# A change to a kernel

A Trainium2 kernel in raw Bass. Each change is traced through the code before it is run; then its result is given, and at the end why.

## The inputs

The reference program's inputs, by name, type and shape:

~~~text
x: float32 [2, 256, 128]
ctx_1024: float32 [2, 512, 128]
mask_BxS2_bf1: bool [2, 512]
mask_BxS2_bk0: bool [2, 512]
L0_attn_Wq: float32 [128, 128]
L0_attn_Aq: float32 [128, 8]
L0_attn_Bq: float32 [8, 128]
L0_attn_Wk: float32 [128, 128]
L0_attn_Ak: float32 [128, 8]
L0_attn_Bk: float32 [8, 128]
L0_attn_Wv: float32 [128, 128]
L0_attn_Av: float32 [128, 8]
L0_attn_Bv: float32 [8, 128]
L0_attn_Wp: float32 [128, 128]
L0_xattn_ln1_s: float32 [128]
L0_xattn_ln1_b: float32 [128]
L0_xattn_lnc_s: float32 [128]
L0_xattn_lnc_b: float32 [128]
L0_xattn_Wq: float32 [128, 1024]
L0_xattn_Wkv: float32 [128, 2048]
L0_xattn_null_kv: float32 [2, 64]
L0_xattn_Wo: float32 [1024, 128]
L0_xattn_lno_s: float32 [128]
L0_xattn_lno_b: float32 [128]
L0_ffn_gate_w: float32 [8, 128]
L0_ffn_balance_bias: float32 [8]
L0_ffn_w1: float32 [8, 256, 128]
L0_ffn_w2: float32 [8, 128, 256]
L1_attn_Wq: float32 [128, 128]
L1_attn_bq: float32 [128]
L1_attn_Wk: float32 [128, 128]
L1_attn_bk: float32 [128]
L1_attn_Wv: float32 [128, 128]
L1_attn_bv: float32 [128]
L1_attn_Wo: float32 [128, 128]
L1_attn_bo: float32 [128]
L1_xattn_Wq: float32 [128, 128]
L1_xattn_bq: float32 [128]
L1_xattn_Wk: float32 [128, 128]
L1_xattn_bk: float32 [128]
L1_xattn_Wv: float32 [128, 128]
L1_xattn_bv: float32 [128]
L1_xattn_Wo: float32 [128, 128]
L1_xattn_bo: float32 [128]
L1_ffn_gate_w: float32 [64, 128]
L1_ffn_gate_b: float32 [64]
L1_ffn_w1: float32 [64, 88, 128]
L1_ffn_w2: float32 [64, 128, 88]
L1_ffn_w3: float32 [64, 88, 128]
L1_ffn_ws1: float32 [176, 128]
L1_ffn_ws2: float32 [128, 176]
L1_ffn_ws3: float32 [176, 128]
~~~

## The kernel

This version passes the check below. Parts that the changes do not touch are left out, as marked.

~~~python
from contextlib import ExitStack
import numpy as np
import concourse.bass as bass
from concourse import mybir
P = 128
B, T, S2 = 2, 256, 512
N = B * T
NT = N // P
H = 16
DH = P // H
XC = 8
XD = 64
E0, F0, K0 = 8, 256, 2
E1, F1, K1, CAP = 64, 88, 6, 64
W = 64
PAD = T + W
EPS_POST, EPS_X = 1e-5, 1e-6
BIG = 1e30
BLK = 384
F32, F16, BF16, U8 = mybir.dt.float32, mybir.dt.float16, mybir.dt.bfloat16, mybir.dt.uint8
ALU = mybir.AluOpType
ACT = mybir.ActivationFunctionType
AX = mybir.AxisListType.X
ds = bass.ds
COLS = ["ln1_s", "ln1_b", "lnc_s", "lnc_b", "a1_bq", "a1_bk", "a1_bv", "x1_bq", "x1_bk", "x1_bv"]
ROWS = ["lno_s", "lno_b", "a1_bo", "x1_bo"]
C_ID, C_HM, C_SL, C_REL, C_WIN, C_NH, C_HALF, C_LT = 0, 128, 144, 160, 544, 1056, 1312, 1314
C_ALL = C_LT + E0 * E0
G_CUM, G_ONE, G_ID, G_SLOT = 0, 128, 640, 768
G_ALL = G_SLOT + E1 * CAP
V_UP, PR_UP = 64.0, 2048.0
# ... lines 32 to 47 left out
    g = np.zeros((P, G_ALL), np.float16)
    g[:, G_CUM:G_CUM + P] = p[:, None] <= j[None]
    g[:, G_ONE:G_ONE + 512] = 1
    g[:, G_ID:G_ID + P] = np.eye(P)
    g[:, G_SLOT:G_SLOT + E1 * CAP] = np.arange(E1 * CAP)[None] // E1 + 1
    return c, g
def decoder(nc, x, ctx, mask_x0, mask_x1, consts, halfs, cols, rows, gate_rows, lora, w_a0, w_x0, wo_x0, null_kv,
            gate0, w_e0, w_a1, w_x1, gate1, w13_e1, w2_e1, ws13, ws2, out):
    with ExitStack() as stack:
        def sb(name, shape, dt=F32):
            return stack.enter_context(nc.sbuf_tensor(name, shape, dt))
        def sem(name):
            return stack.enter_context(nc.semaphore(name))
        ps = stack.enter_context(nc.psum_tensor("ps", [P, 8, 512], F32))
        PT_BANK, O_BANK, Y_BANK = 4, 6, 7
# ... lines 63 to 74 left out
        nkv = sb("nkv", [P, 2])
        wo_all = sb("wo_all", [P, H, P])
# ... lines 77 to 81 left out
        RING = 4
# ... lines 83 to 86 left out
        X = sb("X", [P, NT, P])
        XB = sb("XB", [P, NT, P])
        R = sb("R", [P, NT, P])
        XT = sb("XT", [P, N])
        XN = sb("XN", [P, NT, P])
        XTP = sb("XTP", [P, B, PAD])
        C = sb("C", [P, 8, P])
        CN = sb("CN", [P, 8, P])
        CNT = sb("CNT", [P, B * S2])
        CT = sb("CT", [P, N])
        QT = sb("QT", [P, N])
        KT = sb("KT", [P, B * PAD])
        V = sb("V", [P, 8, P])
        OT = sb("OT", [P, N])
        Kh = sb("Kh", [P, 2, B * PAD])
        VM = P + 16
        Vh = sb("Vh", [P, 2, 8, VM])
        region = sb("region", [P, 8192])
        def part_of(buffer, first, **sizes):
            names = " ".join(sizes)
            width = int(np.prod(list(sizes.values())))
            return buffer[:, first:first + width].rearrange(f"p ({names}) -> p {names}", **sizes)
        NS = part_of(region, 0, i=2, c=1024)
        PR = part_of(region, 2048, i=2, c=1024)
        PTS = part_of(region, 4096, i=2, c=1024)
        NM = sb("NM", [P, 2, 4])
        MN = sb("MN", [P, 2, 4])
        RS = sb("RS", [P, 2, 4])
        RI = sb("RI", [P, 2, 4])
# ... lines 116 to 120 left out
        ve = sb("ve", [P, 4])
        rstd = sb("rstd", [P, 4])
        negpad = sb("negpad", [P, B, S2])
        negrel = sb("negrel", [P, B, BLK])
        zh = sb("zh", [P, P], F16)
        region2 = sb("region2", [P, 5120])
        QC = part_of(region2, 0, i=2, c=N)
        KC = part_of(region2, 1024, i=2, c=B * S2)
        VC = region2[:, 3072:5120].bitcast(F16).rearrange("p (i t h two d) -> p i t h two d", i=2, t=8, h=2, two=2)
        PRH, PRL = (region[:, 6144 + 1024 * k:7168 + 1024 * k].bitcast(F16).rearrange("p (i c) -> p i c", i=2)
                    for k in range(2))
        PTH, PTL = (region[:, 4096 + 1024 * k:5120 + 1024 * k].bitcast(F16).rearrange("p (i c) -> p i c", i=2)
                    for k in range(2))
        PT16 = ps[:, PT_BANK:PT_BANK + 2, :].bitcast(F16)
        OC = sb("OC", [P, 2, 2, N])
        nk2 = sb("nk2", [P, 2])
        nv16 = part_of(region, 6144, a=H, b=H)
        nvo = sb("nvo", [H, P])
        SN = sb("SN", [P, 2, NT, 2])
        DN = sb("DN", [P, 2, 2])
        PN = sb("PN", [P, 2, 2])
        TS = sb("TS", [P, 2, 2])
        PNN = sb("PNN", [P, NT, H])
        PNT = sb("PNT", [H, N])
        Z0 = sb("Z0", [P, NT, E0])
# ... lines 146 to 157 left out
        MC = sb("MC", [P, B])
        MVB = sb("MVB", [P, B])
# ... lines 160 to 163 left out
        MX = sb("MX", [P, NT])
        NMX = sb("NMX", [P, NT])
        SX = sb("SX", [P, NT])
        EX = part_of(CNf, 0, t=NT, e=E1)
        SC = part_of(CNf, 256, t=NT, e=E1)
        SB = part_of(CNf, 512, t=NT, e=E1)
        T8 = sb("T8", [P, NT, 8])
        GTM = part_of(CNf, 768, t=NT, e=E1)
        EQM = part_of(npf, 0, t=NT, e=E1)
        LEAD = E1 // 2
        SCAN = sb("SCAN", [P, 2, NT, LEAD + E1])
        ROOM = sb("ROOM", [P, NT])
        SEL = part_of(npf, 256, t=NT, e=E1)
        SELh = sb("SELh", [P, NT, E1], F16)
        WT = part_of(npf, 512, t=NT, e=E1)
        XH = sb("XH", [P, NT, P], F16)
        XL = sb("XL", [P, NT, P], F16)
        QS = sb("QS", [P, NT, E1], F16)
        PH = region[:].bitcast(F16).rearrange("p (t s e) -> p t s e", t=NT, s=CAP)
        XBT = part_of(region2, 0, e=E1, s=CAP)
        e0f = e0w[:].rearrange("p e k f -> p (e k f)")
        ZG = part_of(e0f[0:F1, :], 0, k=2, n=N)
        ZH = part_of(e0f[0:F1, :], 1024, k=2, n=N)
        PM = part_of(e0f, 2048, i=2, n=N)
        GG = sb("GG", [F1, 2, 2 * CAP])
        HG = sb("HG", [F1, 2, 2 * CAP])
        PW = sb("PW", [P, 2, NT, 2 * CAP])
        YS = sb("YS", [P, 2, P])
# ... lines 192 to 211 left out
        turned = sem("turned")
# ... lines 213 to 269 left out
            nvo_ps = sem("x0_nvo_ps")
            nvo = sem("x0_nvo")
# ... lines 272 to 286 left out
        SEL_DONE = 19
        LAST = 3
        def run_steps(eng, steps, step, before=4, unroll=2):
            for t in range(before):
                step(t, t % 2)
            with eng.Fori(before // unroll, steps // unroll) as i:
                for k in range(unroll):
                    step(unroll * i + k, k % 2)
            for t in range(steps, steps + LAST):
                step(t, t % 2)
        def run_pairs(eng, pair):
            for t in range(RING):
                pair(t, t)
            with eng.Fori(1, PAIRS // RING) as i:
                for r in range(RING):
                    pair(RING * i + r, r)
            for t in range(PAIRS, PAIRS + 2):
                pair(t, t % RING)
        def known(t):
            return isinstance(t, int)
# ... lines 307 to 315 left out
        pads = sem("pads")
# ... lines 317 to 345 left out
        PAIRS = E1 // 2
        block = stack.enter_context(nc.Block())
        @block.sync
        def _(sp):
            sp.dma_start(X[:], x.rearrange("(t p) d -> p t d", p=P)).then_inc(ld.x, 16)
            sp.dma_start(cs[:], consts).then_inc(ld.consts, 16)
            sp.dma_start(lora_sb[:], lora).then_inc(ld.lora, 16)
            sp.dma_start(wa0[:], w_a0).then_inc(ld.w_a0, 16)
            sp.dma_start(C[:], ctx.rearrange("(t p) d -> p t d", p=P)).then_inc(ld.ctx, 16)
            sp.dma_start(vec[:], cols).then_inc(ld.vectors, 16)
            sp.dma_start(row[:], rows.broadcast_to([P, len(ROWS), P])).then_inc(ld.vectors, 16)
            sp.dma_start(grow[:], gate_rows.broadcast_to([P, E0 + E1])).then_inc(ld.vectors, 16)
            sp.dma_start(mask_words[:, 0], mask_x0.broadcast_to([P, B, S2 // 4])).then_inc(ld.mask, 16)
            sp.dma_start(mask_words[:, 1], mask_x1.broadcast_to([P, B, S2 // 4])).then_inc(ld.mask, 16)
            sp.dma_start(hs[:], halfs).then_inc(ld.halfs, 16)
            sp.dma_start(wo_all[:], wo_x0).then_inc(ld.wo_all, 16)
            sp.dma_start(g0w[:], gate0).then_inc(ld.gate0, 16)
            sp.dma_start(e0w[:], w_e0).then_inc(ld.w_e0, 16)
            sp.dma_start(wa1[:], w_a1).then_inc(ld.w_a1, 16)
            sp.dma_start(wx1[:], w_x1).then_inc(ld.late, 16)
            sp.dma_start(g1w[:], gate1).then_inc(ld.late, 16)
            sp.dma_start(ws13_sb[:], ws13).then_inc(ld.late, 16)
            sp.dma_start(ws2_sb[:], ws2).then_inc(ld.late, 16)
            sp.dma_start(nkv[:], null_kv).then_inc(ld.nkv, 16)
            sp.dma_start(x0ring[:, 0], w_x0[0]).then_inc(x0.w_even, 16)
            sp.dma_start(x0ring[:, 1], w_x0[1]).then_inc(x0.w_odd, 16)
            with sp.Fori(1, XC // 2) as i:
                for k, arrived in ((0, x0.w_even), (1, x0.w_odd)):
                    sp.wait_ge(x0.v_ps, 2 * i + k - 1)
                    sp.dma_start(x0ring[:, k], w_x0[ds(2 * i + k, 1)].rearrange("a p k d -> (a p) k d")).then_inc(arrived, 16)
            ring_full = (e1.w0, e1.w1, e1.w2, e1.w3)
            for r in range(RING):
# ... lines 378 to 390 left out
        def _(pool):
            nc.gpsimd.memset(zero[:], 0.0)
            nc.gpsimd.memset(mhalf[:], -0.5)
            nc.gpsimd.memset(zcol[:], 0.0)
            nc.gpsimd.memset(zh[:], 0.0)
            nc.gpsimd.memset(mean_col[:], 1.0 / S2)
            nc.gpsimd.memset(SCAN[:], 0.0)
            nc.gpsimd.memset(Vh[:], 0.0)
            nc.gpsimd.memset(XTP[:], 0.0).then_inc(const_ready, 1)
            pool.wait_ge(ld.consts, 16)
            def root(n):
                pool.wait_ge(const_ready, 1)
                pool.wait_ge(ln_var, n + 1)
                nc.gpsimd.tensor_tensor(rstd[:], ve[:], mhalf[:], ALU.pow).then_inc(ln_rstd, 1)
            def masked_heads(s):
                window = s.kind == "window"
                width = B * PAD if window else N
                tiles = 8 if window else NT
                pool.wait_ge(s.k_out, 1)
                pool.wait_ge(s.act_out, 2)
                pool.wait_ge(const_ready, 1)
                def step(t, p):
                    if not known(t) or t < H:
                        if not known(t) or t >= 2:
                            pool.wait_ge(s.scores, t - 1)
                            pool.wait_ge(const_ready, 1)
                        nc.gpsimd.tensor_tensor(Kh[:, p, 0:width], KT[:, 0:width],
                                                cs[:, ds(t + C_HM, 1)].broadcast_to([P, width]),
                                                ALU.mult).then_inc(s.kh_ready, 1)
                    if not known(t) or t >= 2:
                        if not known(t) or t >= 4:
                            pool.wait_ge(s.heads, t - 3)
                            pool.wait_ge(const_ready, 1)
                        nc.gpsimd.tensor_copy(Vh[:, p, 0:tiles, ds(8 * t - 16, 8)],
                                              zero[:, 0:8 * tiles].rearrange("p (t d) -> p t d", t=tiles)
# ... lines 426 to 428 left out
                        nc.gpsimd.tensor_copy(Vh[:, p, 0:tiles, ds(8 * t, 8)],
                                              V[:, 0:tiles, ds(8 * t - 16, 8)]).then_inc(s.vh_ready, 1)
                for t in range(4):
                    step(t, t % 2)
# ... lines 433 to 437 left out
                for p in range(2):
                    pool.wait_ge(s.heads, H)
                    nc.gpsimd.tensor_copy(Vh[:, p, 0:tiles, 8 * (H + p):8 * (H + p) + 8],
                                          zero[:, 0:8 * tiles].rearrange("p (t d) -> p t d", t=tiles)
                                          ).then_inc(s.pool_chain, 1)
                pool.wait_ge(s.pool_chain, H + 2)
            root(0)
            root(1)
            masked_heads(a0)
            root(2)
            pool.wait_ge(ln_done, 3)
            pool.wait_ge(ld.vectors, 48)
            nc.gpsimd.tensor_tensor(XB[:], X[:], row[:, 1, :].unsqueeze(1).broadcast_to([P, NT, P]),
                                    ALU.add).then_inc(x0.base, 1)
            root(3)
            root(4)
            root(5)
            root(6)
            nc.gpsimd.memset(KT[:].rearrange("p (b k) -> p b k", b=B)[:, :, 0:W], 0.0).then_inc(pads, 1)
            pool.wait_ge(pads, 1)
            pool.wait_ge(ln_done, 7)
            nc.gpsimd.tensor_tensor(XB[:], X[:], row[:, 2, :].unsqueeze(1).broadcast_to([P, NT, P]),
                                    ALU.add).then_inc(a1.bias_added, 1)
            masked_heads(a1)
            root(7)
            pool.wait_ge(ln_done, 8)
            nc.gpsimd.tensor_tensor(XB[:], X[:], row[:, 3, :].unsqueeze(1).broadcast_to([P, NT, P]),
                                    ALU.add).then_inc(x1.bias_added, 1)
# ... lines 466 to 469 left out
        def _(pe):
            def turn(n, k, bank=Y_BANK):
                for t in range(NT):
                    last = nc.tensor.transpose(ps[:, bank, t * P:(t + 1) * P], k[:, t, :], ident)
                last.then_inc(turned, 1)
            def head_steps(s):
                window = s.kind == "window"
# ... lines 477 to 536 left out
            def out_proj(s, w):
                pe.wait_ge(s.act_out, 3)
                for t in range(NT):
                    last = nc.tensor.matmul(ps[:, Y_BANK, t * P:(t + 1) * P], OT[:, t * P:(t + 1) * P], w[:, 3, :],
                                            start=True, stop=True)
                last.then_inc(s.proj, 1)
# ... lines 543 to 551 left out
            pe.wait_ge(turned_out, 1)
            nc.tensor.matmul(ps[:, 1, :], wa0[:, 0, :], XT[:], start=True, stop=True).then_inc(a0.proj, 1)
            nc.tensor.matmul(ps[:, 2, :], wa0[:, 1, :], XT[:], start=True, stop=True).then_inc(a0.proj, 1)
            for t in range(NT):
                last = nc.tensor.matmul(ps[:, 3, t * P:(t + 1) * P], XT[:, t * P:(t + 1) * P], wa0[:, 2, :],
# ... lines 557 to 559 left out
            pe.wait_ge(a0.k_out, 1)
            pe.wait_ge(ld.halfs, 16)
            pe.wait_ge(const_ready, 1)
            head_steps(a0)
            out_proj(a0, wa0)
            for k, src in enumerate((CN[:, 0:4], CN[:, 4:8], None)):
# ... lines 566 to 568 left out
                else:
                    pe.wait_ge(ld.ctx, 16)
                    for t in range(NT):
                        last = nc.tensor.transpose(ps[:, 2, t * P:(t + 1) * P], C[:, 4 * (t // 2) + t % 2, :], ident)
                    last.then_inc(turned, 1)
            pe.wait_ge(x0.null_w, 1)
            pe.wait_ge(ld.wo_all, 16)
            for h in range(H):
                last = nc.tensor.matmul(ps[0:H, 3, 0:P], nv16[:, h, :], wo_all[:, h, :],
                                        start=(h == 0), stop=(h == H - 1))
            last.then_inc(x0.nvo_ps, 1)
            def project_q(c, p):
                pe.wait_ge(x0.w_odd if p else x0.w_even, 16 * (c // 2 + 1) if known(c) else (c - p) * 8 + 16)
                nc.tensor.matmul(ps[:, 0, :], x0ring[:, p, 0, :], XT[:], start=True, stop=True).then_inc(x0.q_ps, 1)
            def project_k(c, p):
                for b in range(B):
                    last = nc.tensor.matmul(ps[:, 2 + b, :], x0ring[:, p, 1, :], CNT[:, b * S2:(b + 1) * S2],
                                            start=True, stop=True)
                last.then_inc(x0.k_ps, 1)
            def project_v(c, p):
                for t in range(8):
                    last = nc.tensor.matmul(ps[:, t // 4, (t % 4) * P:(t % 4 + 1) * P], CNT[:, t * P:(t + 1) * P],
                                            x0ring[:, p, 2, :], start=True, stop=True)
                last.then_inc(x0.v_ps, 1)
            def null_scores(c, p):
                pe.wait_ge(x0.q, c + 1)
                for t in range(NT):
                    last = nc.tensor.matmul(ps[:, 2, 2 * t:2 * t + 2], QC[:, p, t * P:(t + 1) * P], nk2[:],
                                            start=True, stop=True)
                last.then_inc(x0.sn_ps, 1)
            def out_chunk(c, p):
                for k in range(2):
                    for t in range(NT):
                        nc.tensor.matmul(ps[:, Y_BANK, t * P:(t + 1) * P], OC[:, p, k, t * P:(t + 1) * P],
                                         wo_all[:, ds(2 * c + k, 1), :].rearrange("p a d -> p (a d)"),
                                         start=False, stop=False, skip_group_check=True)
            def unit(c, cp, j, last_chunk=False):
                u, p = 4 * c + j, j % 2
                if not known(u) or u < 4 * XC:
                    if j == 0:
                        pe.wait_ge(x0.v, c + 1)
                        pe.wait_ge(x0.v_low, c + 1)
                    elif j == 1:
                        pe.wait_ge(x0.sn, c + 1)
                    elif last_chunk:
                        pe.wait_ge(x0.neg, u - 1)
                    else:
                        pe.wait_ge(x0.k if j == 3 else x0.q, c + 2)
                    b, r = j // 2, XD * p
                    for k in range(2):
                        last = nc.tensor.matmul(ps[:, 2 * p + k, :], QC[r:r + XD, cp, b * T + k * P:b * T + (k + 1) * P],
                                                KC[r:r + XD, cp, b * S2:(b + 1) * S2], start=True, stop=True)
                    last.then_inc(x0.scores, 1)
                    if j == 3 and not last_chunk:
                        pe.wait_ge(x0.neg, 4 * c + 3)
                        project_v(c + 1, 1 - cp)
                if not known(u) or 2 <= u < 4 * XC + 2:
                    for part, (src, ready, used) in enumerate(((PRH, x0.high, x0.flip_act), (PRL, x0.probs, x0.flip_dve))):
                        pe.wait_ge(ready, u - 1)
                        if not known(u) or u >= 3:
                            pe.wait_ge(used, u - 2)
                        for kt in range(4):
                            for k in range(2):
                                last = nc.tensor.transpose(PT16[:, part, kt * T + k * P:kt * T + (k + 1) * P],
                                                           src[:, p, k * S2 + kt * P:k * S2 + (kt + 1) * P], ident16)
                        last.then_inc(x0.flipped, 1)
                if (not known(u) or u >= 3) and (j < 3 or not known(c) or c < XC):
                    vp, w = (cp, 0) if j == 3 else (1 - cp, j + 1)
                    b, h = w // 2, w % 2
                    if not known(u) or u >= 4:
                        pe.wait_ge(x0.oc, u - 3)
                    for part, (src, ready) in enumerate(((PTH, x0.flip_act), (PTL, x0.flip_dve))):
                        pe.wait_ge(ready, u - 2)
                        for kt in range(4):
                            last = nc.tensor.matmul(ps[:, O_BANK, 0:T],
                                                    VC[:, vp, 4 * b + kt, h].rearrange("p two d -> p (two d)"),
                                                    src[:, 1 - p, kt * T:(kt + 1) * T],
                                                    start=(kt == 0 and part == 0), stop=(kt == 3 and part == 1))
                    last.then_inc(x0.heads, 1)
                if j == 0 and (not known(c) or c >= 2):
                    pe.wait_ge(x0.oc, 4 * c - 4)
                    out_chunk(c - 2, cp)
                if not known(u) or u < 4 * XC:
                    if j == 1 and not last_chunk:
                        pe.wait_ge(x0.neg, 4 * c + 1)
                        project_q(c + 1, 1 - cp)
                        pe.wait_ge(x0.neg, 4 * c + 2)
                        project_k(c + 1, 1 - cp)
                    if j == 3 and not last_chunk:
                        pe.wait_ge(x0.neg, 4 * c + 4)
                        null_scores(c + 1, 1 - cp)
            pe.wait_ge(ln_done, 4)
            pe.wait_ge(a0.resid, 1)
            turn(3, XN)
            pe.wait_ge(turned_out, 5)
            project_q(0, 0)
            project_k(0, 0)
            pe.wait_ge(x0.q, 1)
            project_v(0, 0)
            pe.wait_ge(x0.k, 1)
            null_scores(0, 0)
            nc.tensor.matmul(ps[:, Y_BANK, :], zh[:], hs[:, G_ONE:G_ONE + 512], start=True, stop=False,
                             skip_group_check=True)
            for j in range(8):
                unit(j // 4, j // 4, j % 4)
            with pe.Fori(1, XC // 2 - 1) as i:
                for j in range(8):
# ... lines 676 to 678 left out
            for j in range(3):
                unit(XC, 0, j)
            pe.wait_ge(x0.oc, 4 * XC)
            out_chunk(XC - 1, 1)
            pe.wait_ge(x0.probs, 4 * XC)
            for t in range(NT):
                last = nc.tensor.transpose(ps[0:H, 0, t * P:(t + 1) * P], PNN[:, t, :], ident)
            last.then_inc(x0.pnt_ps, 1)
            pe.wait_ge(x0.pnt, 1)
            pe.wait_ge(x0.nvo, 1)
            for t in range(NT):
                last = nc.tensor.matmul(ps[:, Y_BANK, t * P:(t + 1) * P], PNT[:, t * P:(t + 1) * P], nvo[:],
# ... lines 691 to 701 left out
            def hidden(e):
                for k in range(2):
                    if e >= 2:
                        pe.wait_ge(e0.silu, 2 * (e - 2) + k + 1)
                    nc.tensor.matmul(ps[:, 2 * (e % 2) + k, :], e0w[:, e, 0, k * P:(k + 1) * P], XT[:],
                                     start=True, stop=True).then_inc(e0.hidden, 1)
# ... lines 708 to 832 left out
        def _(act):
            nc.scalar.preload_act_table(ACT.Exp)
            def head_steps(s):
                window = s.kind == "window"
                def step(t, p):
# ... lines 838 to 851 left out
                    if not known(t) or 2 <= t < H + 2:
# ... lines 853 to 855 left out
                        w = 512 if window else BLK
                        nc.scalar.copy(PTS[:, p, 0:w], ps[:, PT_BANK, 0:w]).then_inc(s.flip_act, 1)
                run_steps(act, H, step)
            def heads_out(s, bias):
                act.wait_ge(s.heads, H)
                nc.scalar.activation(OT[:], ps[:, O_BANK, :], ACT.Identity, bias=bias).then_inc(s.act_out, 1)
            act.wait_ge(turned, 1)
            nc.scalar.copy(XT[:], ps[:, Y_BANK, :]).then_inc(turned_out, 1)
            act.wait_ge(a0.proj, 1)
            nc.scalar.mul(QT[:], ps[:, 1, :], DH ** -0.5).then_inc(a0.act_out, 1)
            act.wait_ge(a0.proj, 3)
            nc.scalar.copy(V[:, 0:NT, :], ps[:, 3, :].rearrange("p (t d) -> p t d", t=NT)).then_inc(a0.act_out, 1)
            head_steps(a0)
            act.wait_ge(const_ready, 1)
            heads_out(a0, zcol[:])
            act.wait_ge(ld.vectors, 48)
            for k in range(2):
                act.wait_ge(turned, k + 2)
                nc.scalar.activation(CNT[:, k * S2:(k + 1) * S2], ps[:, k, :], ACT.Identity, bias=vec[:, 3:4],
                                     scale=vec[:, 2:3]).then_inc(turned_out, 1)
            act.wait_ge(turned, 4)
            nc.scalar.copy(CT[:], ps[:, 2, :]).then_inc(turned_out, 1)
            act.wait_ge(x0.nvo_ps, 1)
            nc.scalar.copy(nvo[:], ps[0:H, 3, 0:P]).then_inc(x0.nvo, 1)
            act.wait_ge(turned, 5)
            nc.scalar.activation(XT[:], ps[:, Y_BANK, :], ACT.Identity, bias=vec[:, 1:2],
                                 scale=vec[:, 0:1]).then_inc(turned_out, 1)
            def q_out(c, p):
                act.wait_ge(x0.q_ps, c + 1)
                nc.scalar.mul(QC[:, p, :], ps[:, 0, :], -H ** -0.5).then_inc(x0.q, 1)
            def k_out(c, p):
                act.wait_ge(x0.k_ps, c + 1)
                nc.scalar.copy(KC[:, p, :].rearrange("p (b k) -> p b k", b=B), ps[:, 2:4, :]).then_inc(x0.k, 1)
            def v_out(c, p):
                act.wait_ge(x0.v_ps, c + 1)
                nc.scalar.mul(VC[:, p, :, :, 0, :].rearrange("p t h d -> p (t h) d"),
                              ps[:, 0:2, :].rearrange("p b (t d) -> p (b t) d", d=XD), V_UP).then_inc(x0.v, 1)
            def unit(c, cp, j, last_chunk=False):
                u, p = 4 * c + j, j % 2
                if not known(u) or u >= 4:
                    act.wait_ge(x0.heads, u - 3)
                    nc.scalar.mul(OC[:, 1 - cp, p, (j // 2) * T:(j // 2 + 1) * T],
                                  ps[:, O_BANK, 0:T], 1 / (V_UP * PR_UP)).then_inc(x0.oc, 1)
                if not known(u) or u < 4 * XC:
                    if j == 3 and not last_chunk:
                        v_out(c + 1, 1 - cp)
                    act.wait_ge(x0.peak, u + 1)
                    if not known(u) or u >= 2:
                        act.wait_ge(x0.probs, u - 1)
                    for k in range(2):
                        nc.scalar.activation(PR[:, p, k * S2:(k + 1) * S2], NS[:, p, k * S2:(k + 1) * S2], ACT.Exp,
                                             bias=NM[:, p, k:k + 1], scale=-1.0, accum_out=RS[:, p, k:k + 1])
                    nc.scalar.activation(PN[:, p, :], DN[:, p, :], ACT.Exp).then_inc(x0.exps, 1)
                if not known(u) or 2 <= u < 4 * XC + 2:
                    act.wait_ge(x0.flipped, 2 * u - 3)
                    if not known(u) or u >= 4:
                        act.wait_ge(x0.heads, u - 3)
                    nc.scalar.copy(PTH[:, p, :], PT16[:, 0, :]).then_inc(x0.flip_act, 1)
                if (not known(u) or u < 4 * XC) and not last_chunk and j == 1:
                    q_out(c + 1, 1 - cp)
                    k_out(c + 1, 1 - cp)
            q_out(0, 0)
            k_out(0, 0)
            v_out(0, 0)
            for j in range(8):
                unit(j // 4, j // 4, j % 4)
            with act.Fori(1, XC // 2 - 1) as i:
                for j in range(8):
                    unit(2 * i + j // 4, j // 4, j % 4)
            for j in range(8):
                unit(XC - 2 + j // 4, j // 4, j % 4, last_chunk=j >= 4)
            for j in range(4):
                unit(XC, 0, j)
            act.wait_ge(x0.pnt_ps, 1)
            nc.scalar.mul(PNT[:], ps[0:H, 0, :], 1 / PR_UP).then_inc(x0.pnt, 1)
            act.wait_ge(turned, 6)
            nc.scalar.copy(XT[:], ps[:, 0, :]).then_inc(turned_out, 1)
            act.wait_ge(e0.route, 1)
            nc.scalar.activation(EZ0[:], Z0[:], ACT.Exp, scale=-1.0).then_inc(e0.ez, 1)
            for e in range(E0):
                for k in range(2):
# ... lines 937 to 939 left out
                    nc.scalar.activation(H0[:, e % 2, k, :], ps[:, 2 * (e % 2) + k, :], ACT.Silu).then_inc(e0.silu, 1)
            act.wait_ge(turned, 7)
            nc.scalar.copy(XTP[:, :, W:], ps[:, Y_BANK, :].rearrange("p (b t) -> p b t", b=B)).then_inc(turned_out, 1)
            act.wait_ge(a1.proj, 1)
            act.wait_ge(x1m.bq, 1)
# ... lines 945 to 995 left out
        def _(dve):
            def norm(n, src, dst, eps):
                if n:
                    dve.wait_ge(ln_done, n)
                for t in range(NT):
                    last = nc.vector.bn_stats(st[:, t, :], src[:, t, :])
                last.then_inc(ln_chain, 1)
                dve.wait_ge(ln_chain, 2 * n + 1)
                for t in range(NT):
                    last = nc.vector.bn_aggr(mv[:, t, :], st[:, t, :])
                last.then_inc(ln_chain, 1)
                dve.wait_ge(ln_chain, 2 * n + 2)
                nc.vector.tensor_scalar(ve[:], mv[:, :, 1], eps, None, ALU.add).then_inc(ln_var, 1)
                dve.wait_ge(ln_rstd, n + 1)
                for t in range(NT):
                    last = nc.vector.tensor_scalar(dst[:, t, :], src[:, t, :], mv[:, t, 0:1], rstd[:, t:t + 1],
                                                   ALU.subtract, ALU.mult)
                last.then_inc(ln_done, 1)
# ... lines 1014 to 1063 left out
            dve.wait_ge(weff_ps, 1)
            dve.wait_ge(ld.w_a0, 16)
            nc.vector.scalar_tensor_tensor(wa0[:, 0:3, :], ps[:, 0, 0:3 * P].rearrange("p (k d) -> p k d", k=3), 2.0,
                                           wa0[:, 0:3, :], ALU.mult, ALU.add).then_inc(weff, 1)
            dve.wait_ge(a0.proj, 2)
            nc.vector.tensor_copy(KT[:, 0:N], ps[:, 2, :]).then_inc(a0.k_out, 1)
            dve.wait_ge(ld.ctx, 16)
            norm(0, C[:, 0:4], CN[:, 0:4], EPS_X)
            norm(1, C[:, 4:8], CN[:, 4:8], EPS_X)
            dve.wait_ge(ld.nkv, 16)
            nc.vector.tensor_scalar(nk2[:], cs[:, C_HALF:C_HALF + 2], nkv[:, 0:1], None, ALU.mult)
            nc.vector.tensor_scalar(nv16[:].rearrange("p c h -> p (c h)"), cs[:, C_NH:C_NH + H * H], nkv[:, 1:2], None,
# ... lines 1076 to 1081 left out
                                    ALU.add).then_inc(a0.resid, 1)
            dve.wait_ge(a0.resid, 1)
            norm(2, R, X, EPS_POST)
            dve.wait_ge(ln_done, 3)
            norm(3, X, XN, EPS_X)
            dve.wait_ge(x0.negpad, 1)
            def null_out(c, p):
                dve.wait_ge(x0.sn_ps, c + 1)
                nc.vector.tensor_copy(SN[:, p], ps[:, 2, 0:2 * NT].rearrange("p (t h) -> p t h", t=NT)
                                      ).then_inc(x0.sn, 1)
            def value_low(c, p):
                dve.wait_ge(x0.v, c + 1)
                nc.vector.scalar_tensor_tensor(VC[:, p, :, :, 1, :].rearrange("p t h d -> p (t h) d"),
                                               ps[:, 0:2, :].rearrange("p b (t d) -> p (b t) d", d=XD), V_UP,
                                               VC[:, p, :, :, 0, :].rearrange("p t h d -> p (t h) d"),
                                               ALU.mult, ALU.subtract).then_inc(x0.v_low, 1)
            def unit(c, cp, j, last_chunk=False):
                u, p = 4 * c + j, j % 2
                b = j // 2
                if not known(u) or 1 <= u < 4 * XC + 1:
                    q = 1 - p
                    pb, pc = ((j - 1) // 2, c) if j else (1, c - 1)
                    dve.wait_ge(x0.exps, u)
                    for k in range(2):
                        last = nc.vector.tensor_scalar(TS[:, q, k:k + 1], RS[:, q, k:k + 1], PN[:, q, k:k + 1], 1 / PR_UP,
                                                       ALU.add, ALU.mult)
                    last.then_inc(x0.sums, 1)
                    dve.wait_ge(x0.sums, 2 * u - 1)
                    nc.vector.reciprocal(RI[:, q, 0:2], TS[:, q, :]).then_inc(x0.sums, 1)
                    dve.wait_ge(x0.sums, 2 * u)
                    for k in range(2):
                        last = nc.vector.tensor_scalar(PRH[:, q, k * S2:(k + 1) * S2], PR[:, q, k * S2:(k + 1) * S2],
                                                       RI[:, q, k:k + 1], None, ALU.mult)
                    last.then_inc(x0.high, 1)
                if not known(u) or u < 4 * XC:
                    if j == 0:
                        dve.wait_ge(x0.sn, c + 1)
                    dve.wait_ge(x0.scores, u + 1)
                    ns = NS[:, p, :].rearrange("p (k s) -> p k s", k=2)
                    null = SN[:, cp, 2 * b:2 * b + 2, p]
                    nc.vector.tensor_copy(NM[:, p, 0:2], null)
                    for k in range(2):
                        last = nc.vector.tensor_tensor_reduce(out=ns[:, k, :], in0=ps[:, 2 * p + k, :],
                                                              in1=negpad[:, b, :], scale=1.0, scalar=3e38,
                                                              op0=ALU.add, op1=ALU.min, accum_out=MN[:, p, k:k + 1])
                    last.then_inc(x0.neg, 1)
                    dve.wait_ge(x0.neg, u + 1)
                    nc.vector.tensor_tensor(NM[:, p, 0:2], MN[:, p, 0:2], NM[:, p, 0:2], ALU.min).then_inc(x0.low, 1)
                    dve.wait_ge(x0.low, u + 1)
                    nc.vector.tensor_tensor(DN[:, p, :], NM[:, p, 0:2], null, ALU.subtract).then_inc(x0.peak, 1)
                    if j == 3 and not last_chunk:
                        value_low(c + 1, 1 - cp)
                        null_out(c + 1, 1 - cp)
                if not known(u) or 1 <= u < 4 * XC + 1:
                    nc.vector.tensor_tensor(PNN[:, 2 * pb:2 * pb + 2, ds(2 * pc + q, 1)], PN[:, q, :].unsqueeze(2),
                                            RI[:, q, 0:2].unsqueeze(2), ALU.mult)
                    dve.wait_ge(x0.high, u)
                    for k in range(2):
                        last = nc.vector.scalar_tensor_tensor(PRL[:, q, k * S2:(k + 1) * S2], PR[:, q, k * S2:(k + 1) * S2],
                                                              RI[:, q, k:k + 1], PRH[:, q, k * S2:(k + 1) * S2],
                                                              ALU.mult, ALU.subtract)
                    last.then_inc(x0.probs, 1)
                if not known(u) or 2 <= u < 4 * XC + 2:
                    dve.wait_ge(x0.flipped, 2 * u - 2)
                    if not known(u) or u >= 4:
                        dve.wait_ge(x0.heads, u - 3)
                    nc.vector.tensor_copy(PTL[:, p, :], PT16[:, 1, :]).then_inc(x0.flip_dve, 1)
            value_low(0, 0)
            null_out(0, 0)
            for j in range(8):
                unit(j // 4, j // 4, j % 4)
            with dve.Fori(1, XC // 2 - 1) as i:
                for j in range(8):
                    unit(2 * i + j // 4, j // 4, j % 4)
            for j in range(8):
# ... lines 1157 to 1171 left out
            def then(ins):
                chained[0] += 1
                ins.then_inc(e0.comb, 1)
                dve.wait_ge(e0.comb, chained[0])
            def by_expert(a):
                return a.unsqueeze(3).broadcast_to([P, NT, E0, E0])
            def by_rival(a):
                return a.unsqueeze(2).broadcast_to([P, NT, E0, E0])
# ... lines 1180 to 1206 left out
                last.then_inc(e0.acc, 1)
            dve.wait_ge(e0.acc, E0)
            norm(6, R, X, EPS_POST)
            dve.wait_ge(ld.vectors, 48)
            nc.vector.tensor_scalar(scaled_bq[:, 0:1], vec[:, 4:5], DH ** -0.5, None, ALU.mult)
            nc.vector.tensor_scalar(scaled_bq[:, 1:2], vec[:, 7:8], DH ** -0.5, None, ALU.mult).then_inc(x1m.bq, 1)
            dve.wait_ge(pads, 1)
            dve.wait_ge(a1.proj, 2)
            nc.vector.tensor_scalar(KT[:].rearrange("p (b k) -> p b k", b=B)[:, :, W:],
                                    ps[:, 1, :].rearrange("p (b t) -> p b t", b=B), vec[:, 5:6], None,
                                    ALU.add).then_inc(a1.k_out, 1)
            head_steps(a1)
            dve.wait_ge(a1.proj, 4)
# ... lines 1220 to 1235 left out
            dve.wait_ge(x1.proj, 1)
            nc.vector.tensor_scalar(KT[:, 0:N], ps[:, 1, :], vec[:, 8:9], None, ALU.add).then_inc(x1.k_out, 1)
            dve.wait_ge(x1m.rel, 2)
            dve.wait_ge(x1m.flag, 2)
# ... lines 1240 to 1251 left out
            def each(a):
                return a.unsqueeze(2).broadcast_to([P, NT, E1])
            chosen = [0]
            def then1(ins):
                chosen[0] += 1
                ins.then_inc(e1.sel, 1)
                dve.wait_ge(e1.sel, chosen[0])
# ... lines 1259 to 1325 left out
def kernel(**inputs):
    import concourse.bacc as bacc
    from concourse.bass_utils import run_bass_kernel_spmd
    def a(name):
        return np.asarray(inputs[name])
    def t(name):
        return a(name).T
    consts, halfs = shape_constants()
    zeros = np.zeros
    arrays = {
# ... lines 1336 to 1346 left out
        "lora": np.stack([a("L0_attn_Bq"), a("L0_attn_Bk"), a("L0_attn_Bv"),
                          t("L0_attn_Aq"), t("L0_attn_Ak"), t("L0_attn_Av")], 1),
        "w_a0": np.stack([t("L0_attn_Wq"), t("L0_attn_Wk"), t("L0_attn_Wv"), t("L0_attn_Wp")], 1),
        "w_x0": np.stack([a("L0_xattn_Wq").reshape(P, XC, P).transpose(1, 0, 2),
                          a("L0_xattn_Wkv")[:, :XC * P].reshape(P, XC, P).transpose(1, 0, 2),
                          a("L0_xattn_Wkv")[:, XC * P:].reshape(P, XC, P).transpose(1, 0, 2)], 2),
        "wo_x0": np.concatenate([a("L0_xattn_Wo").reshape(H, XD, P).transpose(1, 0, 2)] * 2),
        "null_kv": np.concatenate([t("L0_xattn_null_kv")] * 2),
        "gate0": t("L0_ffn_gate_w"),
        "w_e0": np.stack([a("L0_ffn_w1").transpose(2, 0, 1),
                          a("L0_ffn_w2").reshape(E0, P, 2, P).transpose(3, 0, 2, 1).reshape(P, E0, F0)], 2),
        "w_a1": np.stack([t("L1_attn_Wq"), t("L1_attn_Wk"), t("L1_attn_Wv"), t("L1_attn_Wo")], 1),
        "w_x1": np.stack([a("L1_xattn_Wq"), a("L1_xattn_Wk"), a("L1_xattn_Wv"), a("L1_xattn_Wo")], 1),
# ... lines 1360 to 1367 left out
    for name, v in arrays.items():
        arrays[name] = v = np.ascontiguousarray(v)
        args.append(nc.dram_tensor(f"in_{name}", v.shape, mybir.dt.from_np(v.dtype), kind="ExternalInput").ap())
    result = nc.dram_tensor("out_0", (N, P), F32, kind="ExternalOutput").ap()
# ... lines 1372 to 1375 left out
~~~

## The check

Each version is built for the chip and then run in the instruction-level simulator with its race detector on. The run must end, and the outputs must be finite and agree with the reference within bounds. A version can fail by a data race, a semaphore race, a deadlock, NaN or inf, wrong values, a read of memory that it has not written, or a refusal by the build. The simulator fills memory that was never written with NaN and refuses most reads of bytes that still belong to an earlier tile.

## Change 1, to the kernel above

~~~diff
--- before.py
+++ after.py
@@ -51,7 +51,7 @@
     g[:, G_ID:G_ID + P] = np.eye(P)
     g[:, G_SLOT:G_SLOT + E1 * CAP] = np.arange(E1 * CAP)[None] // E1 + 1
     return c, g
-def decoder(nc, x, ctx, mask_x0, mask_x1, consts, halfs, cols, rows, gate_rows, lora, w_a0, w_x0, wo_x0, null_kv,
+def decoder(nc, x, ctx, mask_x0, mask_x1, consts, halfs, cols, rows, gate_rows, lora, w_a0, w_x0, wq_t_x0, wo_x0, null_kv,
             gate0, w_e0, w_a1, w_x1, gate1, w13_e1, w2_e1, ws13, ws2, out):
     with ExitStack() as stack:
         def sb(name, shape, dt=F32):
@@ -124,7 +124,7 @@
         negrel = sb("negrel", [P, B, BLK])
         zh = sb("zh", [P, P], F16)
         region2 = sb("region2", [P, 5120])
-        QC = part_of(region2, 0, i=2, c=N)
+        QC = (part_of(region2, 0, h=2, c=N), part_of(CN[:].rearrange("p t d -> p (t d)"), 0, h=2, c=N))
         KC = part_of(region2, 1024, i=2, c=B * S2)
         VC = region2[:, 3072:5120].bitcast(F16).rearrange("p (i t h two d) -> p i t h two d", i=2, t=8, h=2, two=2)
         PRH, PRL = (region[:, 6144 + 1024 * k:7168 + 1024 * k].bitcast(F16).rearrange("p (i c) -> p i c", i=2)
@@ -136,7 +136,9 @@
         nk2 = sb("nk2", [P, 2])
         nv16 = part_of(region, 6144, a=H, b=H)
         nvo = sb("nvo", [H, P])
-        SN = sb("SN", [P, 2, NT, 2])
+        wqt = part_of(region, 6400, c=XC, d=P)
+        WN = sb("WN", [P, H])
+        SN = sb("SN", [P, NT, H])
         DN = sb("DN", [P, 2, 2])
         PN = sb("PN", [P, 2, 2])
         TS = sb("TS", [P, 2, 2])
@@ -358,6 +360,8 @@
             sp.dma_start(mask_words[:, 0], mask_x0.broadcast_to([P, B, S2 // 4])).then_inc(ld.mask, 16)
             sp.dma_start(mask_words[:, 1], mask_x1.broadcast_to([P, B, S2 // 4])).then_inc(ld.mask, 16)
             sp.dma_start(hs[:], halfs).then_inc(ld.halfs, 16)
+            sp.dma_start(nkv[:], null_kv).then_inc(ld.nkv, 16)
+            sp.dma_start(wqt, wq_t_x0).then_inc(ld.wo_all, 16)
             sp.dma_start(wo_all[:], wo_x0).then_inc(ld.wo_all, 16)
             sp.dma_start(g0w[:], gate0).then_inc(ld.gate0, 16)
             sp.dma_start(e0w[:], w_e0).then_inc(ld.w_e0, 16)
@@ -366,7 +370,6 @@
             sp.dma_start(g1w[:], gate1).then_inc(ld.late, 16)
             sp.dma_start(ws13_sb[:], ws13).then_inc(ld.late, 16)
             sp.dma_start(ws2_sb[:], ws2).then_inc(ld.late, 16)
-            sp.dma_start(nkv[:], null_kv).then_inc(ld.nkv, 16)
             sp.dma_start(x0ring[:, 0], w_x0[0]).then_inc(x0.w_even, 16)
             sp.dma_start(x0ring[:, 1], w_x0[1]).then_inc(x0.w_odd, 16)
             with sp.Fori(1, XC // 2) as i:
@@ -396,6 +399,7 @@
             nc.gpsimd.memset(mean_col[:], 1.0 / S2)
             nc.gpsimd.memset(SCAN[:], 0.0)
             nc.gpsimd.memset(Vh[:], 0.0)
+            nc.gpsimd.memset(QC[0], 0.0)
             nc.gpsimd.memset(XTP[:], 0.0).then_inc(const_ready, 1)
             pool.wait_ge(ld.consts, 16)
             def root(n):
@@ -450,11 +454,13 @@
             nc.gpsimd.tensor_tensor(XB[:], X[:], row[:, 1, :].unsqueeze(1).broadcast_to([P, NT, P]),
                                     ALU.add).then_inc(x0.base, 1)
             root(3)
+            pool.wait_ge(turned, 3)
+            nc.gpsimd.memset(QC[1], 0.0).then_inc(pads, 1)
             root(4)
             root(5)
             root(6)
             nc.gpsimd.memset(KT[:].rearrange("p (b k) -> p b k", b=B)[:, :, 0:W], 0.0).then_inc(pads, 1)
-            pool.wait_ge(pads, 1)
+            pool.wait_ge(pads, 2)
             pool.wait_ge(ln_done, 7)
             nc.gpsimd.tensor_tensor(XB[:], X[:], row[:, 2, :].unsqueeze(1).broadcast_to([P, NT, P]),
                                     ALU.add).then_inc(a1.bias_added, 1)
@@ -572,10 +578,13 @@
                         last = nc.tensor.transpose(ps[:, 2, t * P:(t + 1) * P], C[:, 4 * (t // 2) + t % 2, :], ident)
                     last.then_inc(turned, 1)
             pe.wait_ge(x0.null_w, 1)
-            pe.wait_ge(ld.wo_all, 16)
+            pe.wait_ge(ld.wo_all, 32)
             for h in range(H):
                 last = nc.tensor.matmul(ps[0:H, 3, 0:P], nv16[:, h, :], wo_all[:, h, :],
                                         start=(h == 0), stop=(h == H - 1))
+            last.then_inc(x0.nvo_ps, 1)
+            for c in range(XC):
+                last = nc.tensor.matmul(ps[:, 3, P + 2 * c:P + 2 * c + 2], wqt[:, c, :], nk2[:], start=True, stop=True)
             last.then_inc(x0.nvo_ps, 1)
             def project_q(c, p):
                 pe.wait_ge(x0.w_odd if p else x0.w_even, 16 * (c // 2 + 1) if known(c) else (c - p) * 8 + 16)
@@ -590,12 +599,6 @@
                     last = nc.tensor.matmul(ps[:, t // 4, (t % 4) * P:(t % 4 + 1) * P], CNT[:, t * P:(t + 1) * P],
                                             x0ring[:, p, 2, :], start=True, stop=True)
                 last.then_inc(x0.v_ps, 1)
-            def null_scores(c, p):
-                pe.wait_ge(x0.q, c + 1)
-                for t in range(NT):
-                    last = nc.tensor.matmul(ps[:, 2, 2 * t:2 * t + 2], QC[:, p, t * P:(t + 1) * P], nk2[:],
-                                            start=True, stop=True)
-                last.then_inc(x0.sn_ps, 1)
             def out_chunk(c, p):
                 for k in range(2):
                     for t in range(NT):
@@ -609,15 +612,18 @@
                         pe.wait_ge(x0.v, c + 1)
                         pe.wait_ge(x0.v_low, c + 1)
                     elif j == 1:
-                        pe.wait_ge(x0.sn, c + 1)
+                        if known(c) and c == 0:
+                            pe.wait_ge(x0.k, 1)
+                        else:
+                            pe.wait_ge(x0.neg, 4 * c)
                     elif last_chunk:
                         pe.wait_ge(x0.neg, u - 1)
                     else:
                         pe.wait_ge(x0.k if j == 3 else x0.q, c + 2)
-                    b, r = j // 2, XD * p
+                    b = j // 2
                     for k in range(2):
-                        last = nc.tensor.matmul(ps[:, 2 * p + k, :], QC[r:r + XD, cp, b * T + k * P:b * T + (k + 1) * P],
-                                                KC[r:r + XD, cp, b * S2:(b + 1) * S2], start=True, stop=True)
+                        last = nc.tensor.matmul(ps[:, 2 * p + k, :], QC[cp][:, p, b * T + k * P:b * T + (k + 1) * P],
+                                                KC[:, cp, b * S2:(b + 1) * S2], start=True, stop=True)
                     last.then_inc(x0.scores, 1)
                     if j == 3 and not last_chunk:
                         pe.wait_ge(x0.neg, 4 * c + 3)
@@ -654,19 +660,20 @@
                         project_q(c + 1, 1 - cp)
                         pe.wait_ge(x0.neg, 4 * c + 2)
                         project_k(c + 1, 1 - cp)
-                    if j == 3 and not last_chunk:
-                        pe.wait_ge(x0.neg, 4 * c + 4)
-                        null_scores(c + 1, 1 - cp)
             pe.wait_ge(ln_done, 4)
             pe.wait_ge(a0.resid, 1)
             turn(3, XN)
             pe.wait_ge(turned_out, 5)
             project_q(0, 0)
             project_k(0, 0)
+            pe.wait_ge(x0.nvo, 2)
+            for t in range(NT):
+                last = nc.tensor.matmul(ps[:, Y_BANK, t * H:(t + 1) * H], XT[:, t * P:(t + 1) * P], WN[:],
+                                        start=True, stop=True)
+            last.then_inc(x0.sn_ps, 1)
             pe.wait_ge(x0.q, 1)
             project_v(0, 0)
-            pe.wait_ge(x0.k, 1)
-            null_scores(0, 0)
+            pe.wait_ge(x0.sn, 1)
             nc.tensor.matmul(ps[:, Y_BANK, :], zh[:], hs[:, G_ONE:G_ONE + 512], start=True, stop=False,
                              skip_group_check=True)
             for j in range(8):
@@ -877,12 +884,17 @@
             nc.scalar.copy(CT[:], ps[:, 2, :]).then_inc(turned_out, 1)
             act.wait_ge(x0.nvo_ps, 1)
             nc.scalar.copy(nvo[:], ps[0:H, 3, 0:P]).then_inc(x0.nvo, 1)
+            act.wait_ge(x0.nvo_ps, 2)
+            nc.scalar.copy(WN[:], ps[:, 3, P:P + H]).then_inc(x0.nvo, 1)
             act.wait_ge(turned, 5)
             nc.scalar.activation(XT[:], ps[:, Y_BANK, :], ACT.Identity, bias=vec[:, 1:2],
                                  scale=vec[:, 0:1]).then_inc(turned_out, 1)
             def q_out(c, p):
                 act.wait_ge(x0.q_ps, c + 1)
-                nc.scalar.mul(QC[:, p, :], ps[:, 0, :], -H ** -0.5).then_inc(x0.q, 1)
+                for k in range(2):
+                    r = XD * k
+                    last = nc.scalar.mul(QC[p][r:r + XD, k, :], ps[r:r + XD, 0, :], -H ** -0.5)
+                last.then_inc(x0.q, 1)
             def k_out(c, p):
                 act.wait_ge(x0.k_ps, c + 1)
                 nc.scalar.copy(KC[:, p, :].rearrange("p (b k) -> p b k", b=B), ps[:, 2:4, :]).then_inc(x0.k, 1)
@@ -917,6 +929,7 @@
             q_out(0, 0)
             k_out(0, 0)
             v_out(0, 0)
+            act.wait_ge(pads, 1)
             for j in range(8):
                 unit(j // 4, j // 4, j % 4)
             with act.Fori(1, XC // 2 - 1) as i:
@@ -1085,10 +1098,6 @@
             dve.wait_ge(ln_done, 3)
             norm(3, X, XN, EPS_X)
             dve.wait_ge(x0.negpad, 1)
-            def null_out(c, p):
-                dve.wait_ge(x0.sn_ps, c + 1)
-                nc.vector.tensor_copy(SN[:, p], ps[:, 2, 0:2 * NT].rearrange("p (t h) -> p t h", t=NT)
-                                      ).then_inc(x0.sn, 1)
             def value_low(c, p):
                 dve.wait_ge(x0.v, c + 1)
                 nc.vector.scalar_tensor_tensor(VC[:, p, :, :, 1, :].rearrange("p t h d -> p (t h) d"),
@@ -1114,12 +1123,10 @@
                                                        RI[:, q, k:k + 1], None, ALU.mult)
                     last.then_inc(x0.high, 1)
                 if not known(u) or u < 4 * XC:
-                    if j == 0:
-                        dve.wait_ge(x0.sn, c + 1)
                     dve.wait_ge(x0.scores, u + 1)
                     ns = NS[:, p, :].rearrange("p (k s) -> p k s", k=2)
-                    null = SN[:, cp, 2 * b:2 * b + 2, p]
-                    nc.vector.tensor_copy(NM[:, p, 0:2], null)
+                    null = SN[:, 2 * b:2 * b + 2, ds(2 * c + p, 1)]
+                    nc.vector.tensor_scalar(NM[:, p, 0:2].unsqueeze(2), null, 1.0, None, ALU.mult)
                     for k in range(2):
                         last = nc.vector.tensor_tensor_reduce(out=ns[:, k, :], in0=ps[:, 2 * p + k, :],
                                                               in1=negpad[:, b, :], scale=1.0, scalar=3e38,
@@ -1128,10 +1135,9 @@
                     dve.wait_ge(x0.neg, u + 1)
                     nc.vector.tensor_tensor(NM[:, p, 0:2], MN[:, p, 0:2], NM[:, p, 0:2], ALU.min).then_inc(x0.low, 1)
                     dve.wait_ge(x0.low, u + 1)
-                    nc.vector.tensor_tensor(DN[:, p, :], NM[:, p, 0:2], null, ALU.subtract).then_inc(x0.peak, 1)
+                    nc.vector.tensor_tensor(DN[:, p, :].unsqueeze(2), NM[:, p, 0:2].unsqueeze(2), null, ALU.subtract).then_inc(x0.peak, 1)
                     if j == 3 and not last_chunk:
                         value_low(c + 1, 1 - cp)
-                        null_out(c + 1, 1 - cp)
                 if not known(u) or 1 <= u < 4 * XC + 1:
                     nc.vector.tensor_tensor(PNN[:, 2 * pb:2 * pb + 2, ds(2 * pc + q, 1)], PN[:, q, :].unsqueeze(2),
                                             RI[:, q, 0:2].unsqueeze(2), ALU.mult)
@@ -1147,7 +1153,9 @@
                         dve.wait_ge(x0.heads, u - 3)
                     nc.vector.tensor_copy(PTL[:, p, :], PT16[:, 1, :]).then_inc(x0.flip_dve, 1)
             value_low(0, 0)
-            null_out(0, 0)
+            dve.wait_ge(x0.sn_ps, 1)
+            nc.vector.tensor_scalar(SN[:], ps[:, Y_BANK, 0:NT * H].rearrange("p (t h) -> p t h", t=NT), -H ** -0.5, None,
+                                    ALU.mult).then_inc(x0.sn, 1)
             for j in range(8):
                 unit(j // 4, j // 4, j % 4)
             with dve.Fori(1, XC // 2 - 1) as i:
@@ -1210,7 +1218,7 @@
             dve.wait_ge(ld.vectors, 48)
             nc.vector.tensor_scalar(scaled_bq[:, 0:1], vec[:, 4:5], DH ** -0.5, None, ALU.mult)
             nc.vector.tensor_scalar(scaled_bq[:, 1:2], vec[:, 7:8], DH ** -0.5, None, ALU.mult).then_inc(x1m.bq, 1)
-            dve.wait_ge(pads, 1)
+            dve.wait_ge(pads, 2)
             dve.wait_ge(a1.proj, 2)
             nc.vector.tensor_scalar(KT[:].rearrange("p (b k) -> p b k", b=B)[:, :, W:],
                                     ps[:, 1, :].rearrange("p (b t) -> p b t", b=B), vec[:, 5:6], None,
@@ -1350,6 +1358,7 @@
         "w_x0": np.stack([a("L0_xattn_Wq").reshape(P, XC, P).transpose(1, 0, 2),
                           a("L0_xattn_Wkv")[:, :XC * P].reshape(P, XC, P).transpose(1, 0, 2),
                           a("L0_xattn_Wkv")[:, XC * P:].reshape(P, XC, P).transpose(1, 0, 2)], 2),
+        "wq_t_x0": t("L0_xattn_Wq").reshape(XC, P, P).transpose(1, 0, 2),
         "wo_x0": np.concatenate([a("L0_xattn_Wo").reshape(H, XD, P).transpose(1, 0, 2)] * 2),
         "null_kv": np.concatenate([t("L0_xattn_null_kv")] * 2),
         "gate0": t("L0_ffn_gate_w"),
~~~

### Trace

1. Hunks in order.
 - `decoder` gains the parameter `wq_t_x0` between `w_x0` and `wo_x0`.
 - `QC` becomes a pair: `QC[0]` in `region2` 0..1023, `QC[1]` over all 1024 columns of `CN`.
 - `wqt` is placed at `region` 6400..7423; `WN` is new; `SN` becomes [P, NT, H].
 - Sync queue: `nkv` moves earlier, and the `wqt` load raises `ld.wo_all`.
 - Pool: `memset(QC[0])` early, then `memset(QC[1])` after `turned` 3 raising `pads`; the pads waits go to 2.
 - PE: waits for 32; a second group into bank 3, columns 128..143, with a second `x0.nvo_ps`.
 - PE: `null_scores` removed; the j == 1 waits change; score operands cover 128 rows; one null-score product goes into bank 7.
 - ACT: a copy to `WN`, `q_out` by halves, a `pads` wait.
 - DVE: `null_out` removed, `SN` written once, `null` indexed by `ds`, pads wait 2.
 - Host: the array `wq_t_x0`.

2. Is the host layout right? `t("L0_xattn_Wq")` is reshaped to (8, 128, 128) and transposed (1, 0, 2), so `wqt[j, c, d]` holds Wq[d, 128c + j]. `matmul(..., wqt[:, c, :], nk2[:])` gives for each d the sum over j of Wq[d, 128c + j] * nk2[j, k], at column 128 + 2c + k. `WN` column 2c + k is head 2c + k. The product `XT` by `WN` gives tokens by heads, and DVE multiplies by `-H ** -0.5`, the factor `q_out` carried before. The dictionary position after "w_x0" matches the parameter position. The call itself is left out.

3. Are the loads complete before use? `ld.wo_all` now receives 16 + 16, and PE waits for 32, the total of both. `nk2` is written by DVE before the `nv16` operation; PE's `x0.null_w` wait is the printed gate, though the increment is in a left-out line. `wqt` is later overlaid by `PRH` and `PRL`. The first `PRH` write is in DVE unit u = 1 after `x0.exps` 1, which follows scores issued on PE after the `wqt` matmuls; matmuls complete in program order. That overlay is ordered.

4. Is `CN` free for `QC[1]`? `turned` counts 1 for the first transpose, 2 and 3 for the two halves of `CN`. The Pool memset waits for 3, so both reads of `CN` have ended. It raises `pads` to 1, ACT waits for that before its units, and `q_out(1, 1)` first writes `QC[1]` in unit 1. `pads` 2 comes from the later `KT` memset on the same engine, and both waits for that memset now ask for 2. Could this wait cycle? Pool reaches the memset after `root(3)`, which needs only DVE's `norm(3)`; PE's `turn(3, XN)` depends on that too. No cycle.

5. Are the other halves of `QC` defined and right? `QC[0]` is zeroed in front of the memset that raises `const_ready`, and ACT waits for that before `heads_out(a0, ...)`. `q_out` writes rows 0..63 in slot 0 and rows 64..127 in slot 1, so the rest stays 0. A product over 128 rows with all of `KC` therefore yields the same head score. The two ACT writes start at partitions 0 and 64, and the increment sits on the second in a strict FIFO.

6. Do the changed j == 1 waits protect banks 2 and 3? At c = 0, unit 1 waits for `x0.k` 1, so `k_out(0, 0)` has read them. At c = 2 it waits for `x0.neg` 8, so DVE has finished unit 7, the last reader. `k_out(2)` came earlier on ACT than `v_out(2)`, and unit 8 waited for `x0.v` 3. At c = 7, `neg` 28 covers unit 27 likewise. These close.

7. Is `SN` ordered without the removed `x0.sn` wait on DVE? DVE writes `SN` and raises `x0.sn`; PE waits for `x0.sn` 1 before the bank 7 clear and the first score; DVE's first read of `SN` follows `x0.scores` 1. The chain closes through PE. The views are [P, 2, 1] on both sides, and `ds(2 * c + p, 1)` runs from 0 to 15. At bank 7, PE writes after `turned_out` 5, when ACT has left that bank, and does not write it again until `x0.sn`.

8. Now bank 3, with two groups. PE issues sixteen matmuls into `ps[0:H, 3, 0:P]`, and `last.then_inc(x0.nvo_ps, 1)` makes the semaphore 1. Directly afterwards, with no wait, eight matmuls go to `ps[:, 3, P + 2 * c:P + 2 * c + 2]`. ACT runs `act.wait_ge(x0.nvo_ps, 1)` and then `nc.scalar.copy(nvo[:], ps[0:H, 3, 0:P])`. What keeps that read from the eight writes? PE's next related wait is `pe.wait_ge(x0.nvo, 2)`, after all of them. ACT's wait for 2 stands after the copy. Nothing orders the pair.

9. Do disjoint columns make it harmless? The bytes are disjoint: columns 0..127 against 128..143. Both touch bank 3 in partitions 0..15, the first quadrant. The Trainium skill's PSUM page says the hardware does not arbitrate between a TensorE write and a ScalarE read in one bank and quadrant, even at disjoint columns; it raises a collision, and a reader mostly gets wrong data. In time they meet easily: ACT finishes `CT` and sits at the `nvo_ps` wait while PE may still be held by the weight load. The increment then releases ACT while eight matmuls are queued.

10. Does the `start=True` of the second group damage the first sum? It clears only written-bits, and the first group is already complete, so its data stay. The `WN` read follows `nvo_ps` 2, after the last of the eight. `project_k(0, 0)` touches bank 3 only after `turned_out` 5, behind the `WN` copy on ACT. Only the `nvo` copy is exposed.

11. Space grows by 64 bytes for `WN` and 192 for `SN` per partition. No new operand breaks a printed engine rule: Pool touches SBUF only, and the PSUM readers are ACT and DVE.

12. Weighing: the arithmetic, the aliases and the removed waits close. The one open pair is PE's second group writing bank 3 while ACT copies `nvo` out of the same bank and quadrant. No semaphore separates them, and the release point makes overlap the expected schedule. The forecast is a PSUM bank conflict reported as a race; the remaining doubt is whether disjoint columns of one bank are flagged.

Verdict before the run: it fails with a data race (chance of passing: 22 in 100).

### Result

The version failed with a data race.

~~~text
PsumBankConflict: PSUM bank conflict (core 0): Activation READ(ps) and the earlier PE WRITE(ps) both use PSUM bank 3, partitions 0-31, and nothing orders them: the earlier instruction is PE instruction #278 and engine Activation is only synchronized with PE instructions through #270.
Prior Instruction I-795 :  PE Matmult out=[dt.float32@ps_set+1678:[[4096, 128], [1, 2]]] in=[dt.float32@nk2_set:[[2, 128], [1, 2]], dt.float32@region_set+7296:[[8192, 128], [1, 128]]] start_tensor_calc=True stop_tensor_calc=True tile_size=(128, 128) tile_position=(0, 0)  update:S[x0_nvo_ps]++1
Current Instruction I-2822 : ACT TensorCopy wait:S[x0_nvo_ps]>=1 out=[dt.float32@nvo_set:[[128, 16], [1, 128]]] in=[dt.float32@ps_set+1536:[[4096, 16], [1, 128]]]  update:S[x0_nvo]++1
~~~

## Trying a fix

Step 8 found this fault: I-2822, the `nvo` copy, waits only for `x0_nvo_ps` 1, PE instruction #270, while I-795 (#278), the eighth `wqt` matmul, writes bank 3. The copy must wait for both groups; ACT's count supplies that without holding PE.

~~~diff
--- before.py
+++ after.py
@@ -883,7 +883,6 @@
             act.wait_ge(turned, 4)
             nc.scalar.copy(CT[:], ps[:, 2, :]).then_inc(turned_out, 1)
-            act.wait_ge(x0.nvo_ps, 1)
+            act.wait_ge(x0.nvo_ps, 2)
             nc.scalar.copy(nvo[:], ps[0:H, 3, 0:P]).then_inc(x0.nvo, 1)
-            act.wait_ge(x0.nvo_ps, 2)
             nc.scalar.copy(WN[:], ps[:, 3, P:P + H]).then_inc(x0.nvo, 1)
             act.wait_ge(turned, 5)
~~~

Count 2 arrives with the last `wqt` matmul, so both ACT copies follow every write of the two groups. PE issues both groups without waiting for `x0.nvo`, so no cycle arises, and `project_k(0, 0)` still follows the copies through `turned_out` 5. The number of increments and the space are unchanged. The remaining risk is a second fault hidden behind this one, chiefly a left-out user of `region` or `CN`. Chance of passing: 84 in 100.

The patched version passed the check.

The run confirms that waiting for count 2 closes the conflict and that no second fault was hidden in the simulated run; the patched version was not run on a chip. The patch cures the fault: the `nvo` copy now follows all eight matmuls. "The copy must wait for both groups" is too strong: `pe.wait_ge(x0.nvo, 1)` before those matmuls would order the pair too.

## Why change 1 failed

Bank and quadrant decide, not columns: the Trainium skill's PSUM page says that a TensorE write against a ScalarE read there raises an error on a chip whenever the two overlap, and that the reader mostly gets wrong data. In the kernel before the change, the next PE write to the bank was `project_k(0, 0)`, behind `turned_out` 5, which ACT raises after the `nvo` copy.

The trace in hindsight. The forecast before the run was right. Step 8 decided it, by finding no wait between the first `x0.nvo_ps` increment and the eight matmuls, and step 9 supplied the bank-and-quadrant rule; both hold. The result settles the doubt left in step 12: disjoint columns of one bank are flagged. Step 3 rested on a left-out line for the `x0.null_w` increment. The patched version keeps the aliases, the `SN` chain and the changed waits of steps 3 to 7, and passes with them.

To carry over. When a second matmul group is packed into free columns of a PSUM bank, check by bank and quadrant that the other engine's read of the first group is ordered against the new writes: either the read waits for the last of the new writes there, or the new writes wait for the read.
